# A change to a kernel

A Trainium2 kernel in raw Bass. Each change is traced through the code before it is run; then its result is given, and at the end why.

## The kernel

This version passes the check below. Parts that the changes do not touch are left out, as marked.

~~~python
from contextlib import ExitStack
import numpy as np
import concourse.bass as bass
from concourse import mybir
F32 = mybir.dt.float32
F32R = mybir.dt.float32r
I32 = mybir.dt.int32
ALU = mybir.AluOpType
ACT = mybir.ActivationFunctionType
P = 128
FEATURES = 26
VECTORS = FEATURES + 1
DIM = 128
BATCH = 2048
TILES = BATCH // P
TILES_PER_UNIT = 2
UNITS = TILES // TILES_PER_UNIT
UNIT = TILES_PER_UNIT * P
ONE_HOT = [1, 10, 13, 14, 15, 22, 0]
GATHERED = [f for f in range(FEATURES) if f not in ONE_HOT]
ONE_HOT_TABLES = len(ONE_HOT)
ORDER = [0] + [f + 1 for f in GATHERED] + [f + 1 for f in ONE_HOT]
TRANSPOSED = 1 + len(GATHERED)
PER_BANK = 4
BANKFULS = TRANSPOSED // PER_BANK
SLOT = 32
SAMPLES_PER_GROUP = P // SLOT
GROUPS = P // SAMPLES_PER_GROUP
UNIT_GROUPS = TILES_PER_UNIT * GROUPS
BATCH_GROUPS = 8
BATCHES = GROUPS // BATCH_GROUPS
ROW_STEP = VECTORS + 1
PAIR_J = VECTORS - 1
PAIR_K = (VECTORS - 1) // 2
PAIRS = VECTORS * (VECTORS - 1) // 2
PAIR_CHUNKS = 3
PAIR_ROWS = PAIRS // PAIR_CHUNKS
J_PER_CHUNK = PAIR_ROWS // PAIR_K
HIDDEN1 = 512
HIDDEN2 = 256
H1_CHUNKS = HIDDEN1 // P
H2_CHUNKS = HIDDEN2 // P
ONE_HOT_RING = 16
PREFILL = 8
BEFORE_SCORES = 10
def chunking(rows):
    chunks = -(-rows // P)
    while rows % chunks:
        chunks += 1
    return chunks, rows // chunks
def pair_rows():
    rows = []
    for c in range(PAIR_CHUNKS):
        js = range(c * J_PER_CHUNK, min((c + 1) * J_PER_CHUNK, PAIR_J))
        flat = [ROW_STEP * j + k for j in js for k in range(1, PAIR_K + 1)]
        rows += flat
    rows += [ROW_STEP * j + PAIR_K + 1 for j in range(PAIRS - PAIR_J * PAIR_K)]
    return [(x // VECTORS, x % VECTORS) for x in rows]
def top1_row_order():
    place = {}
    for n in range(VECTORS):
        for m in range(n + 1, VECTORS):
            place[n, m] = DIM + len(place)
    pairs = []
    for n, m in pair_rows():
        a, b = sorted((ORDER[n], ORDER[m]))
        pairs.append(place[a, b])
    return list(range(DIM)) + list(range(DIM + PAIRS, 2 * DIM + PAIRS)) + pairs
def dlrm_tower(nc, dense, ids, one_hot_ids, tables, w1, w2, mlp_columns, out):
    chunks_of, rows_of = zip(*(chunking(tables[f].shape[0]) for f in ONE_HOT))
    total_chunks = sum(chunks_of)
    first_chunk = [sum(chunks_of[:k]) for k in range(ONE_HOT_TABLES)]
    max_chunks = max(chunks_of)
    chunk_kinds = sorted(set(chunks_of))
    early = range(ONE_HOT_TABLES // 2 + 1)
    late = range(len(early), ONE_HOT_TABLES)
    dense_v = dense.rearrange("(p t) d -> p t d", t=TILES)
    ids_v = ids.rearrange("(p t) f -> p (t f)", t=TILES)
    out_v = out.rearrange("(p t) x -> p (t x)", t=TILES)
    w1_pairs = w1[2 * DIM :, :].rearrange("(c r) o -> r c o", r=PAIR_ROWS)
    products = nc.dram_tensor("products_scratch", [VECTORS * VECTORS, UNIT], F32).ap()
# ... lines 82 to 85 left out
    with ctx:
        def sb(name, shape, dt=F32):
            return ctx.enter_context(nc.sbuf_tensor(name, shape, dt))
        def pb(name, shape, dt=F32):
            return ctx.enter_context(nc.psum_tensor(name, shape, dt))
        def sem(name):
            return ctx.enter_context(nc.semaphore(name))
# ... lines 93 to 96 left out
        E = sb("E", [P, 2, TILES_PER_UNIT, P * SLOT])
        staging = E[:, 1, :, :].rearrange("p j x -> p (j x)").rearrange("p (c d) -> p c d", d=DIM)
        table_hi = sb("table_hi", [P, total_chunks, DIM], F32R)
        table_lo = sb("table_lo", [P, total_chunks, DIM], F32R)
        row_number_i = sb("row_number_i", [P, len(chunk_kinds), max_chunks], I32)
        row_number = sb("row_number", [P, len(chunk_kinds), max_chunks])
        ids_spread = sb("ids_spread", [P, 2, ONE_HOT_TABLES, UNIT], I32)
        one_hot = sb("one_hot", [P, ONE_HOT_RING, UNIT], F32R)
        prods = sb("prods", [P, VECTORS, UNIT_GROUPS])
        dense_t = sb("dense_t", [P, 2, SAMPLES_PER_GROUP, TILES_PER_UNIT, GROUPS])
        pairs_t = sb("pairs_t", [P, PAIR_CHUNKS, UNIT])
        w1_dense = sb("w1_dense", [P, HIDDEN1])
        w1_pair = sb("w1_pair", [P, PAIR_CHUNKS, HIDDEN1])
        w2_sb = sb("w2_sb", [P, H1_CHUNKS, HIDDEN2])
        columns = sb("columns", [P, H1_CHUNKS + 2 * H2_CHUNKS])
        b1_sb = columns[:, :H1_CHUNKS]
        b2_sb = columns[:, H1_CHUNKS : H1_CHUNKS + H2_CHUNKS]
# ... lines 114 to 134 left out
        hi_done = sem("hi_done")
        lo_done = sem("lo_done")
        row_number_done = sem("row_number_done")
        spread0_landed = sem("spread0_landed")
        spread_landed = sem("spread_landed")
        one_hot_ready = sem("one_hot_ready")
        one_hot_used = sem("one_hot_used")
        mlp_done = sem("mlp_done")
# ... lines 143 to 148 left out
        prods_stored = sem("prods_stored")
        pairs_landed = sem("pairs_landed")
        last_stored = sem("last_stored")
        last_landed = sem("last_landed")
        weights_landed = sem("weights_landed")
        w1_dense_ready = sem("w1_dense_ready")
        out_stored = sem("out_stored")
        WEIGHT_LOADS = 4
        HIDDEN = H1_CHUNKS + H2_CHUNKS
        ACC_MLP = HIDDEN + 1
        PER_UNIT = ONE_HOT_TABLES + ACC_MLP
        assert PER_UNIT % 2 == 0
        def is_unit(u, which):
            return isinstance(u, int) and u == which
        def uses_before(u):
            return (u - 1) * PER_UNIT + (ONE_HOT_TABLES + len(early))
        def lookup_use(u, k):
            if is_unit(u, 0):
                return k
            if is_unit(u, 1) and k in early:
                return ONE_HOT_TABLES + k
            if k in late:
                return uses_before(u) + (k - late.start)
            return uses_before(u - 1) + (len(late) + k + HIDDEN * (k >= 1) + (k >= 2))
        def mlp_use(u):
            if is_unit(u, UNITS - 1):
                return mlp_use(u - 1) + ACC_MLP
            return uses_before(u + 1) + (len(late) + (0 if is_unit(u, UNITS - 2) else 1))
        def any_unit(u):
            return u if isinstance(u, int) else 3
        def lookup_bank(u, k):
            return acc[lookup_use(any_unit(u), k) % 2]
        def mlp_bank(u, i):
            return acc[(mlp_use(any_unit(u)) + i) % 2]
        def scores_bank(u):
            return mlp_bank(u, HIDDEN + (0 if is_unit(u, UNITS - 2) else 1))
        READS = BATCHES * TILES_PER_UNIT // 2
        def e_out(q, j, n0, n):
            v = E[:, q, j, :].rearrange("p (g s n) -> p n s g", n=SLOT, s=SAMPLES_PER_GROUP)
            return v[:, n0 : n0 + n, :, :]
        def last_bank(j, i):
            return acc[(mlp_use(UNITS - 1) + j * ACC_MLP + i) % 2]
        def ahead(engine, count):
            if not isinstance(count, int):
                engine.compute_val(count)
            return count
        def wait(engine, semaphore, count):
            if not (isinstance(count, int) and count == 0):
                engine.wait_ge(semaphore, count)
        def all_units(engine, unit):
            unit(0, 0)
            with engine.Fori(0, UNITS // 2 - 1) as pair:
                for q in (1, 0):
                    unit(pair * 2 + (2 - q), q)
            unit(UNITS - 1, 1)
        block = ctx.enter_context(nc.Block())
        def load_pairs(engine, part, cols, landed):
            if part < PAIR_CHUNKS:
                j0 = part * J_PER_CHUNK
                j1 = min(j0 + J_PER_CHUNK, PAIR_J)
                dst = pairs_t[0 : (j1 - j0) * PAIR_K, part, cols]
                src = products_diag[j0:j1, 1 : PAIR_K + 1, cols]
            else:
                main = (PAIR_J - (PAIR_CHUNKS - 1) * J_PER_CHUNK) * PAIR_K
                dst = pairs_t[main:PAIR_ROWS, PAIR_CHUNKS - 1, cols]
                src = products_diag[0 : PAIR_ROWS - main, PAIR_K + 1, cols]
            engine.dma_start(dst, src).then_inc(landed, 16)
        def store_tile(engine, j, s, stored):
            engine.dma_start(
                products_store_tile[:, :, j, s, :],
                prods[s * SLOT : s * SLOT + VECTORS, :, j * GROUPS : (j + 1) * GROUPS],
            ).then_inc(stored, 16)
        def move_last_tile(engine, first, stored, landed):
            for b in range(2):
                engine.wait_ge(dots_read[b], UNITS * READS)
            engine.wait_ge(pairs_landed, UNITS * 64)
            for s in range(first, SAMPLES_PER_GROUP, 2):
                store_tile(engine, 1, s, stored)
            engine.wait_ge(prods_stored, UNITS * 64 + 32)
            engine.wait_ge(last_stored, 32)
            engine.wait_ge(acc_read, mlp_use(UNITS - 2) + H1_CHUNKS)
            for part in range(first, PAIR_CHUNKS + 1, 2):
                load_pairs(engine, part, slice(P, UNIT), landed)
        @block.gpsimd
        def _(pool):
            nc.gpsimd.memset(identity[:], 0.0).then_inc(identity_blank, 1)
            for kind, chunks in enumerate(chunk_kinds):
                nc.gpsimd.iota(
                    row_number_i[:, kind, :chunks], pattern=[[1, chunks]], base=0, channel_multiplier=chunks
                ).then_inc(iota_done, 1)
            pool.wait_ge(identity_blank, 1)
            nc.gpsimd.affine_select(
                out=identity[:], in_=identity[:], compare_op=ALU.not_equal, fill=1.0, base=0,
                pattern=[[-1, P]], channel_multiplier=1,
            ).then_inc(identity_ready, 1)
            pool.wait_ge(ids_landed, 16)
            def unit(u, q):
                nc.gpsimd.tensor_copy(
                    idx[:, q, :], ids_all[:, bass.ds(u * (TILES_PER_UNIT * FEATURES), TILES_PER_UNIT * FEATURES)]
                ).then_inc(idx_ready, 1)
                idx_count = ahead(pool, u + 1)
                for j in range(TILES_PER_UNIT):
                    for i, f in enumerate(GATHERED):
                        n = i + 1
                        if n == 1 or n % PER_BANK == 0:
                            pool.wait_ge(ids_landed, 16)
                            if j == 0 and n == 1:
                                pool.wait_ge(idx_ready, idx_count)
                            wait(pool, turned_done[j][n // PER_BANK], u)
                        col = j * FEATURES + f
                        pool.indirect_dma_start(
                            out=rows[:, j, n, :], out_offset=None, in_=tables[f],
                            in_offset=bass.IndirectOffsetOnAxis(ap=idx[:, q, col : col + 1], axis=0),
                        ).then_inc(rows_landed[j][n // PER_BANK], 16)
            all_units(pool, unit)
            move_last_tile(pool, 1, last_stored, last_landed)
        @block.sync
        def _(sp):
            sp.dma_start(ids_all[:], ids_v).then_inc(ids_landed, 16)
            def load_spread(u, q):
                if not (isinstance(u, int) and u < 2):
                    made_count = ahead(sp, (u - 1) * total_chunks)
                    last_count = ahead(sp, (u - 1) * 16)
                    sp.wait_ge(table_landed[0], 16)
                    sp.wait_ge(one_hot_ready, made_count)
                    sp.wait_ge(spread_landed, last_count)
                sp.dma_start(
                    ids_spread[:, q, :, :].rearrange("p k x -> p (k x)"),
                    one_hot_ids[bass.ds(u, 1), :].partition_broadcast(P),
                ).then_inc(spread0_landed if is_unit(u, 0) else spread_landed, 16)
            def load_dense(u):
                if not (is_unit(u, 0)):
                    turned_count = ahead(sp, u)
                    sp.wait_ge(table_landed[0], 16)
                    for j in range(TILES_PER_UNIT):
                        sp.wait_ge(turned_done[j][0], turned_count)
                sp.dma_start(
                    rows[:, :, 0, :], dense_v[:, bass.ds(u * TILES_PER_UNIT, TILES_PER_UNIT), :]
                ).then_inc(dense_landed, 16)
            def load_table(k):
                sp.dma_start(
                    staging[: rows_of[k], first_chunk[k] : first_chunk[k] + chunks_of[k], :],
                    tables[ONE_HOT[k]].rearrange("(r c) d -> r c d", c=chunks_of[k]),
                ).then_inc(table_landed[k], 16)
            load_table(0)
            load_spread(0, 0)
            load_table(1)
            load_dense(0)
            for k in range(2, ONE_HOT_TABLES):
                sp.wait_ge(table_landed[k - 2], 16)
                load_table(k)
            sp.wait_ge(table_landed[ONE_HOT_TABLES - 1], 16)
            load_spread(1, 1)
            sp.dma_start(
                w1_dense_parts[:], w1[0 : 2 * DIM, :].rearrange("(h p) o -> p h o", p=DIM)
            ).then_inc(weights_landed, 16)
            sp.dma_start(w1_pair[:PAIR_ROWS], w1_pairs).then_inc(weights_landed, 16)
            sp.dma_start(w2_sb[:], w2.rearrange("(c p) o -> p c o", p=P)).then_inc(weights_landed, 16)
            sp.dma_start(columns[:], mlp_columns).then_inc(weights_landed, 16)
            def unit(u, q):
                if not (is_unit(u, UNITS - 1)):
                    load_dense(u + 1)
                    load_spread(u + 2, q)
                if is_unit(u, UNITS - 1):
                    return last_unit()
                dots_count = ahead(sp, (u + 1) * READS)
                pairs_count = ahead(sp, u * 64)
                for b in range(2):
                    sp.wait_ge(dots_read[b], dots_count)
                wait(sp, pairs_landed, pairs_count)
                for s in range(SAMPLES_PER_GROUP):
                    sp.dma_start(
                        products_store[:, :, s, :], prods[s * SLOT : s * SLOT + VECTORS, :, :]
                    ).then_inc(prods_stored, 16)
                free_count = mlp_use(u - 1) + H1_CHUNKS if not (is_unit(u, 0)) else 0
                free_count = ahead(sp, free_count)
                sp.wait_ge(prods_stored, (u + 1) * 64)
                wait(sp, acc_read, free_count)
                for part in range(PAIR_CHUNKS + 1):
                    load_pairs(sp, part, slice(0, UNIT), pairs_landed)
            def last_unit():
                u = UNITS - 1
                for b in range(2):
                    sp.wait_ge(dots_read[b], u * READS + READS // 2)
                sp.wait_ge(pairs_landed, u * 64)
                for s in range(SAMPLES_PER_GROUP):
                    store_tile(sp, 0, s, prods_stored)
                sp.wait_ge(prods_stored, (u + 1) * 64)
                sp.wait_ge(acc_read, mlp_use(u - 1) + H1_CHUNKS)
                for part in range(PAIR_CHUNKS + 1):
                    load_pairs(sp, part, slice(0, P), pairs_landed)
                move_last_tile(sp, 0, prods_stored, pairs_landed)
            all_units(sp, unit)
            sp.wait_ge(acc_read, mlp_use(UNITS - 1) + TILES_PER_UNIT * ACC_MLP)
            sp.dma_start(out_v, y[:]).then_inc(out_stored, 16)
            sp.wait_ge(out_stored, 16)
        def tile_steps(u, j):
# ... lines 346 to 357 left out
            for g in range(BANKFULS):
# ... lines 359 to 361 left out
                if g == 1 and j == 1 and not is_unit(u, 0):
                    yield "scores", None
        def batch_quadrants(j, batch, b):
            g0 = j * GROUPS + batch * BATCH_GROUPS
            for s in range(SAMPLES_PER_GROUP):
                lo = s * SLOT
                src = dots[b][lo : lo + VECTORS, :, s * VECTORS : (s + 1) * VECTORS]
                dst = prods[lo : lo + VECTORS, :, g0 : g0 + BATCH_GROUPS].rearrange("p m g -> p g m")
                yield dst, src
        @block.scalar
        def _(act):
            def lookup_out(u, bank, q, k):
                act.wait_ge(one_hot_used, u * total_chunks + first_chunk[k] + chunks_of[k])
                n = TRANSPOSED + k
                for j in range(TILES_PER_UNIT):
                    dst = E[:, q, j, :].rearrange("p (g s n) -> p n s g", n=SLOT, s=SAMPLES_PER_GROUP)
                    last = nc.scalar.copy(
                        dst[:, n, :, :], bank[:, j * P : (j + 1) * P].rearrange("p (s g) -> p s g", g=GROUPS)
                    )
                last.then_inc(acc_read, 1)
            def turn_out(u, q, j, g):
                act.wait_ge(turned_done[j][g], u + 1)
                bank = (j * BANKFULS + g) % 2
                src = turned[bank][:, :, :].rearrange("p n (s g) -> p n s g", g=GROUPS)
                if g == 0:
                    nc.scalar.copy(dense_t[:, q, :, j, :], src[:, 0, :, :])
                nc.scalar.copy(e_out(q, j, g * PER_BANK, PER_BANK), src).then_inc(turned_read[bank], 1)
            def prologue_out(k):
                lookup_out(0, acc[k % 2], 0, k)
                if 1 <= k <= BANKFULS:
                    turn_out(0, 0, 0, k - 1)
            for k in range(ONE_HOT_TABLES):
                act.wait_ge(table_landed[k], 16)
                r, c, c0 = rows_of[k], chunks_of[k], first_chunk[k]
                nc.scalar.copy(
                    table_hi[:r, c0 : c0 + c, :], staging[:r, c0 : c0 + c, :]
                ).then_inc(hi_done, 1)
                if k >= 1:
                    prologue_out(k - 1)
            prologue_out(ONE_HOT_TABLES - 1)
            def hidden_out(u, done, bank, cols, after):
                act.wait_ge(weights_landed, 16 * WEIGHT_LOADS)
                n = cols.stop - cols.start
                for i in range(HIDDEN):
                    act.wait_ge(mlp_done, done + (i + 1))
                    src = bank(i)[:, :n]
                    if i < H1_CHUNKS:
                        last = nc.scalar.activation(h1[:, i, cols], src, ACT.Relu, bias=b1_sb[:, i : i + 1])
                    else:
                        c = i - H1_CHUNKS
                        if i == H1_CHUNKS:
                            wait(act, scores_done, u)
                        if n == UNIT:
                            dst = h2[:, c, :, :].rearrange("p j (s g) -> p s j g", g=GROUPS)
                            src = src.rearrange("p (s j g) -> p s j g", j=TILES_PER_UNIT, g=GROUPS)
                        else:
                            dst = h2[:, c, cols.start // P, :]
                        last = nc.scalar.activation(dst, src, ACT.Relu, bias=b2_sb[:, c : c + 1])
                    last.then_inc(acc_read, 1)
                    after(i)
            def score_out(done, bank, col, n):
                act.wait_ge(mlp_done, done + ACC_MLP)
                nc.scalar.copy(y[:, bass.ds(col, n)], bank[:, :n]).then_inc(acc_read, 1)
            def unit(u, q):
                def unit_score_out():
                    score_out((u - 1) * ACC_MLP, scores_bank(u - 1), (u - 1) * TILES_PER_UNIT, TILES_PER_UNIT)
                for j in range(TILES_PER_UNIT):
                    for kind, x in tile_steps(u, j):
                        if kind == "turn":
                            turn_out(u, q, j, x)
                        elif kind == "scores":
                            unit_score_out()
                        else:
                            to, k = x
                            lookup_out(to, lookup_bank(to, k), q if to is u else 1 - q, k)
                    if j == 0:
                        wait(act, prods_stored, u * 64)
                    for batch in range(0, BATCHES, 2):
                        act.wait_ge(dots_done[0], u * READS + ((j * BATCHES + batch) // 2 + 1))
                        for dst, src in batch_quadrants(j, batch, 0):
                            last = nc.scalar.copy(dst, src)
                        last.then_inc(dots_read[0], 1)
                    if j == 0 and not is_unit(u, 0):
                        hidden_out(
                            u - 1, (u - 1) * ACC_MLP, lambda i: mlp_bank(u - 1, i), slice(0, UNIT),
                            lambda i: turn_out(u, q, 1, i) if is_unit(u, UNITS - 1) and i < BANKFULS else None,
                        )
                    if j == 1 and is_unit(u, UNITS - 1):
                        unit_score_out()
            def last_mlp_out(j):
                done = (UNITS - 1 + j) * ACC_MLP
                hidden_out(
                    UNITS - 1 + j, done, lambda i: last_bank(j, i), slice(j * P, (j + 1) * P), lambda i: None
                )
                score_out(done, last_bank(j, ACC_MLP - 1), (UNITS - 1) * TILES_PER_UNIT + j, 1)
            all_units(act, unit)
            for j in range(TILES_PER_UNIT):
                last_mlp_out(j)
        one_hot_order = [(k, c) for k in range(ONE_HOT_TABLES) for c in range(chunks_of[k])]
        early_chunks = first_chunk[late.start]
        def ring_used(u, i):
            last = i - ONE_HOT_RING
            if last < 0:
                last = max(x for x in range(total_chunks) if x % ONE_HOT_RING == i) - total_chunks
            return u * total_chunks + last + 1
        @block.vector
        def _(dve):
            def one_hots(u, q, first, end):
                for i in range(first, end):
                    k, c = one_hot_order[i]
                    r = rows_of[k]
                    if not (is_unit(u, 0) and i < ONE_HOT_RING):
                        dve.wait_ge(one_hot_used, ring_used(u, i))
                    kind = chunk_kinds.index(chunks_of[k])
                    nc.vector.tensor_scalar(
                        one_hot[:r, i % ONE_HOT_RING, :], ids_spread[:r, q, k, :], row_number[:r, kind, c : c + 1],
                        None, ALU.is_equal,
                    ).then_inc(one_hot_ready, 1)
            def zero_pads(q):
                nc.vector.memset(
                    E[:, q, :, :].rearrange("p j (x n) -> p (j x) n", n=SLOT)[:, :, VECTORS:SLOT], 0.0
                ).then_inc(pads_zeroed, 1)
            def make_scores(mlps, read, tile):
                dve.wait_ge(acc_read, read)
                wait(dve, mlp_done, mlps * ACC_MLP)
                nc.vector.tensor_scalar(
                    scores[:, tile, :], h2[:, 0, tile, :], w3_sb[:, 0:1], None, ALU.mult
                ).then_inc(partial_scores_done, 1)
                dve.wait_ge(partial_scores_done, mlps + 1)
                nc.vector.scalar_tensor_tensor(
                    scores[:, tile, :], h2[:, 1, tile, :], w3_sb[:, 1:2], scores[:, tile, :], ALU.mult, ALU.add
                ).then_inc(scores_done, 1)
            nc.vector.memset(ones[:], 1.0).then_inc(ones_ready, 1)
            zero_pads(0)
            dve.wait_ge(iota_done, len(chunk_kinds))
            for kind, chunks in enumerate(chunk_kinds):
                nc.vector.tensor_copy(
                    row_number[:, kind, :chunks], row_number_i[:, kind, :chunks]
                ).then_inc(row_number_done, 1)
            dve.wait_ge(row_number_done, len(chunk_kinds))
            for k in range(ONE_HOT_TABLES):
                r, c, c0 = rows_of[k], chunks_of[k], first_chunk[k]
                dve.wait_ge(table_landed[k], 16)
                dve.wait_ge(hi_done, k + 1)
                nc.vector.tensor_tensor(
                    table_lo[:r, c0 : c0 + c, :], staging[:r, c0 : c0 + c, :],
                    table_hi[:r, c0 : c0 + c, :].bitcast(F32), ALU.subtract,
                ).then_inc(lo_done, 1)
                if k == 0:
                    dve.wait_ge(spread0_landed, 16)
                one_hots(0, 0, c0, c0 + c)
            dve.wait_ge(spread_landed, 16)
            one_hots(1, 1, 0, PREFILL)
            def unit(u, q):
                for j in range(TILES_PER_UNIT):
                    if j == 0 and is_unit(u, 0):
                        made = ONE_HOT_RING
                        one_hots(1, 1, PREFILL, made)
                    elif j == 0:
                        one_hots(u, q, early_chunks + PREFILL, total_chunks)
                        if not is_unit(u, UNITS - 1):
                            dve.wait_ge(spread_landed, (u + 1) * 16)
                            made = first_chunk[1]
                            one_hots(u + 1, 1 - q, 0, made)
                    else:
                        if not (is_unit(u, 0) or is_unit(u, UNITS - 1)):
                            one_hots(u + 1, 1 - q, made, made + BEFORE_SCORES)
                            made += BEFORE_SCORES
                        if not is_unit(u, 0):
                            make_scores(u - 1, mlp_use(u - 1) + HIDDEN, slice(0, TILES_PER_UNIT))
                        if not is_unit(u, UNITS - 1):
                            one_hots(u + 1, 1 - q, made, early_chunks)
                    if j == 0:
                        wait(dve, prods_stored, u * 64)
                    for batch in range(1, BATCHES, 2):
                        dve.wait_ge(dots_done[1], u * READS + ((j * BATCHES + batch) // 2 + 1))
                        for dst, src in batch_quadrants(j, batch, 1):
                            last = nc.vector.tensor_copy(dst, src)
                        last.then_inc(dots_read[1], 1)
                        if j == 1 and batch == 1 and not is_unit(u, UNITS - 1):
                            one_hots(u + 1, 1 - q, early_chunks, early_chunks + PREFILL)
                    if j == 0 and is_unit(u, 0):
                        dve.wait_ge(lo_done, ONE_HOT_TABLES)
                        zero_pads(1)
                        dve.wait_ge(weights_landed, 16 * WEIGHT_LOADS)
                        nc.vector.tensor_tensor(
                            w1_dense[:], w1_dense_parts[:, 0, :], w1_dense_parts[:, 1, :], ALU.add
                        ).then_inc(w1_dense_ready, 1)
            all_units(dve, unit)
            for j in range(TILES_PER_UNIT):
                make_scores(
                    UNITS - 1 + j, mlp_use(UNITS - 1) + j * ACC_MLP + HIDDEN, slice(j, j + 1)
                )
        @block.tensor
        def _(pe):
            def lookup(u, use, bank, k):
                c0 = first_chunk[k]
                if not (isinstance(use, int) and use < 2):
                    pe.wait_ge(acc_read, use - 1)
                for i in range(c0, c0 + chunks_of[k]):
                    r = rows_of[k]
                    pe.wait_ge(one_hot_ready, u * total_chunks + i + 1)
                    hot = one_hot[:r, i % ONE_HOT_RING, :]
                    nc.tensor.matmul(bank[:, :UNIT], table_hi[:r, i, :], hot, start=(i == c0), stop=False)
                    nc.tensor.matmul(
                        bank[:, :UNIT], table_lo[:r, i, :], hot, start=False, stop=(i == c0 + chunks_of[k] - 1)
                    ).then_inc(one_hot_used, 1)
            def turn(u, j, g):
                i = j * BANKFULS + g
                if g == 0:
                    pe.wait_ge(dense_landed, (u + 1) * 16)
                    pe.wait_ge(rows_landed[j][g], (u + 1) * (16 * (PER_BANK - 1)))
                else:
                    pe.wait_ge(rows_landed[j][g], (u + 1) * (16 * PER_BANK))
                wait(pe, turned_read[i % 2], u * BANKFULS + i // 2)
                for n in range(PER_BANK):
                    last = nc.tensor.transpose(
                        turned[i % 2][:, n, :], rows[:, j, g * PER_BANK + n, :], identity[:]
                    )
                last.then_inc(turned_done[j][g], 1)
            pe.wait_ge(identity_ready, 1)
            for k in range(ONE_HOT_TABLES):
                pe.wait_ge(lo_done, k + 1)
                lookup(0, k, acc[k % 2], k)
                if 1 <= k <= BANKFULS:
                    turn(0, 0, k - 1)
            pe.wait_ge(ones_ready, 1)
            def dot_products(u, q, j):
                if j == 0:
                    pe.wait_ge(acc_read, lookup_use(u, ONE_HOT_TABLES - 1) + 1)
                    pe.wait_ge(pads_zeroed, 1 if is_unit(u, 0) else 2)
                for b in range(2):
                    i = (j + 1) * BANKFULS
                    pe.wait_ge(turned_read[b], u * BANKFULS + (i + 1 - b) // 2)
                for batch in range(BATCHES):
                    b = batch % 2
                    wait(pe, dots_read[b], u * READS + (j * BATCHES + batch) // 2)
                    for x in range(BATCH_GROUPS):
                        at = (batch * BATCH_GROUPS + x) * P
                        four = E[:, q, j, at : at + P]
                        last = nc.tensor.matmul(
                            dots[b][: P - SLOT + VECTORS, x, : SAMPLES_PER_GROUP * VECTORS].rearrange(
                                "p (s m) -> p s m", m=VECTORS
                            ),
                            four[:, : P - SLOT + VECTORS],
                            four.rearrange("p (s m) -> p s m", m=SLOT)[:, :, :VECTORS],
                            start=True, stop=True,
                        )
                    last.then_inc(dots_done[b], 1)
            def hidden_layers(use, bank_of, pairs_count, dense_cols, cols, after):
                n = cols.stop - cols.start
                pe.wait_ge(w1_dense_ready, 1)
                pe.wait_ge(weights_landed, 16 * WEIGHT_LOADS)
                for i in range(H1_CHUNKS):
                    bank = bank_of(i)[:, :n]
                    pe.wait_ge(acc_read, use + (i - 1))
                    outs = slice(i * P, (i + 1) * P)
                    nc.tensor.matmul(bank, w1_dense[:, outs], dense_cols, start=True, stop=False)
                    if i == 0:
                        pe.wait_ge(pairs_landed, pairs_count)
                        if is_unit(pairs_count, UNITS * 64 + 32):
                            pe.wait_ge(last_landed, 32)
                    for c in range(PAIR_CHUNKS):
                        last = nc.tensor.matmul(
                            bank, w1_pair[:PAIR_ROWS, c, outs], pairs_t[:PAIR_ROWS, c, cols],
                            start=False, stop=(c == PAIR_CHUNKS - 1),
                        )
                    last.then_inc(mlp_done, 1)
                    after(i)
                for i in range(H2_CHUNKS):
                    bank = bank_of(H1_CHUNKS + i)[:, :n]
                    for c in range(H1_CHUNKS):
                        pe.wait_ge(acc_read, use + (max(c + 1, H1_CHUNKS - 1) if i == 0 else H1_CHUNKS))
                        last = nc.tensor.matmul(
                            bank, w2_sb[:, c, i * P : (i + 1) * P], h1[:, c, cols],
                            start=(c == 0), stop=(c == H1_CHUNKS - 1),
                        )
                    last.then_inc(mlp_done, 1)
                    after(H1_CHUNKS + i)
            def sum_scores(mlps, bank, tiles):
                pe.wait_ge(scores_done, mlps)
                for x, j in enumerate(tiles):
                    last = nc.tensor.matmul(bank[:, x : x + 1], scores[:, j, :], ones[:], start=True, stop=True)
                last.then_inc(mlp_done, 1)
            def unit(u, q):
                for j in range(TILES_PER_UNIT):
                    for kind, x in tile_steps(u, j):
                        if kind == "turn":
                            turn(u, j, x)
                        elif kind == "scores":
                            sum_scores(u, scores_bank(u - 1), range(TILES_PER_UNIT))
                        else:
                            to, k = x
                            lookup(to, lookup_use(to, k), lookup_bank(to, k), k)
                    dot_products(u, q, j)
                    if j == 0 and not is_unit(u, 0):
                        hidden_layers(
                            mlp_use(u - 1), lambda i: mlp_bank(u - 1, i), u * 64,
                            dense_t[:, 1 - q, :, :, :].rearrange("p s j g -> p (s j g)"), slice(0, UNIT),
                            lambda i: turn(u, 1, i) if is_unit(u, UNITS - 1) and i < BANKFULS else None,
                        )
                    if j == 1 and is_unit(u, UNITS - 1):
                        sum_scores(u, scores_bank(u - 1), range(TILES_PER_UNIT))
            all_units(pe, unit)
            for j in range(TILES_PER_UNIT):
                hidden_layers(
                    mlp_use(UNITS - 1) + j * ACC_MLP, lambda i: last_bank(j, i), UNITS * 64 + j * 32,
                    dense_t[:, 1, :, j, :], slice(j * P, (j + 1) * P), lambda i: None,
                )
                sum_scores(UNITS + j, last_bank(j, ACC_MLP - 1), range(j, j + 1))
def kernel(**inputs):
# ... lines 673 to 689 left out
    ap = {
        name: nc.dram_tensor(name, a.shape, mybir.dt.from_np(a.dtype), kind="ExternalInput").ap()
        for name, a in placed.items()
    }
    out = nc.dram_tensor("out", (BATCH, 1), F32, kind="ExternalOutput").ap()
# ... lines 695 to 701 left out
~~~

## The check

Each version is built for the chip and then run in the instruction-level simulator with its race detector on. The run must end, and the outputs must be finite and agree with the reference within bounds. A version can fail by a data race, a semaphore race, a deadlock, NaN or inf, wrong values, a read of memory that it has not written, or a refusal by the build. The simulator fills memory that was never written with NaN and refuses most reads of bytes that still belong to an earlier tile.

## Change 1, to the kernel above

~~~diff
--- before.py
+++ after.py
@@ -40,7 +40,7 @@
 HIDDEN2 = 256
 H1_CHUNKS = HIDDEN1 // P
 H2_CHUNKS = HIDDEN2 // P
-ONE_HOT_RING = 16
+ONE_HOT_RING = 12
 PREFILL = 8
 BEFORE_SCORES = 10
 def chunking(rows):
@@ -67,13 +67,14 @@
         pairs.append(place[a, b])
     return list(range(DIM)) + list(range(DIM + PAIRS, 2 * DIM + PAIRS)) + pairs
 def dlrm_tower(nc, dense, ids, one_hot_ids, tables, w1, w2, mlp_columns, out):
+    early = range(ONE_HOT_TABLES // 2 + 1)
+    late = range(len(early), ONE_HOT_TABLES)
     chunks_of, rows_of = zip(*(chunking(tables[f].shape[0]) for f in ONE_HOT))
     total_chunks = sum(chunks_of)
     first_chunk = [sum(chunks_of[:k]) for k in range(ONE_HOT_TABLES)]
+    early_chunks = first_chunk[late.start]
     max_chunks = max(chunks_of)
     chunk_kinds = sorted(set(chunks_of))
-    early = range(ONE_HOT_TABLES // 2 + 1)
-    late = range(len(early), ONE_HOT_TABLES)
     dense_v = dense.rearrange("(p t) d -> p t d", t=TILES)
     ids_v = ids.rearrange("(p t) f -> p (t f)", t=TILES)
     out_v = out.rearrange("(p t) x -> p (t x)", t=TILES)
@@ -100,13 +101,19 @@
         table_lo = sb("table_lo", [P, total_chunks, DIM], F32R)
         row_number_i = sb("row_number_i", [P, len(chunk_kinds), max_chunks], I32)
         row_number = sb("row_number", [P, len(chunk_kinds), max_chunks])
-        ids_spread = sb("ids_spread", [P, 2, ONE_HOT_TABLES, UNIT], I32)
+        ids_spread = [sb(f"ids_spread_{x}", [P, len(part), UNIT], I32) for x, part in (("early", early), ("late", late))]
         one_hot = sb("one_hot", [P, ONE_HOT_RING, UNIT], F32R)
         prods = sb("prods", [P, VECTORS, UNIT_GROUPS])
         dense_t = sb("dense_t", [P, 2, SAMPLES_PER_GROUP, TILES_PER_UNIT, GROUPS])
         pairs_t = sb("pairs_t", [P, PAIR_CHUNKS, UNIT])
+        pairs_hi = sb("pairs_hi", [P, PAIR_CHUNKS, UNIT], F32R)
+        pairs_lo = sb("pairs_lo", [P, PAIR_CHUNKS, UNIT], F32R)
         w1_dense = sb("w1_dense", [P, HIDDEN1])
-        w1_pair = sb("w1_pair", [P, PAIR_CHUNKS, HIDDEN1])
+        w1_pair_hi = sb("w1_pair_hi", [P, PAIR_CHUNKS, HIDDEN1], F32R)
+        w1_pair_lo = sb("w1_pair_lo", [P, PAIR_CHUNKS, HIDDEN1], F32R)
+        w1_pair = prods[:].rearrange("p m x -> p (m x)")[:PAIR_ROWS, : PAIR_CHUNKS * HIDDEN1].rearrange(
+            "p (c o) -> p c o", c=PAIR_CHUNKS
+        )
         w2_sb = sb("w2_sb", [P, H1_CHUNKS, HIDDEN2])
         columns = sb("columns", [P, H1_CHUNKS + 2 * H2_CHUNKS])
         b1_sb = columns[:, :H1_CHUNKS]
@@ -135,8 +142,7 @@
         hi_done = sem("hi_done")
         lo_done = sem("lo_done")
         row_number_done = sem("row_number_done")
-        spread0_landed = sem("spread0_landed")
-        spread_landed = sem("spread_landed")
+        spread_landed = [sem(f"spread_landed_{x}") for x in ("early", "late")]
         one_hot_ready = sem("one_hot_ready")
         one_hot_used = sem("one_hot_used")
         mlp_done = sem("mlp_done")
@@ -151,7 +157,10 @@
         last_stored = sem("last_stored")
         last_landed = sem("last_landed")
         weights_landed = sem("weights_landed")
-        w1_dense_ready = sem("w1_dense_ready")
+        w1_hi_done = sem("w1_hi_done")
+        w1_ready = sem("w1_ready")
+        pairs_hi_done = sem("pairs_hi_done")
+        pairs_ready = sem("pairs_ready")
         out_stored = sem("out_stored")
         WEIGHT_LOADS = 4
         HIDDEN = H1_CHUNKS + H2_CHUNKS
@@ -218,6 +227,19 @@
                 products_store_tile[:, :, j, s, :],
                 prods[s * SLOT : s * SLOT + VECTORS, :, j * GROUPS : (j + 1) * GROUPS],
             ).then_inc(stored, 16)
+        def pairs_hi_out(engine, mlps, cols):
+            if mlps_landed := (UNITS * 64 + 32 if is_unit(mlps, UNITS) else None):
+                engine.wait_ge(pairs_landed, mlps_landed)
+                engine.wait_ge(last_landed, 32)
+            else:
+                engine.wait_ge(pairs_landed, (mlps + 1) * 64)
+            nc.scalar.copy(pairs_hi[:PAIR_ROWS, :, cols], pairs_t[:PAIR_ROWS, :, cols]).then_inc(pairs_hi_done, 1)
+        def pairs_lo_out(engine, mlps, cols):
+            engine.wait_ge(pairs_hi_done, mlps + 1)
+            nc.vector.tensor_tensor(
+                pairs_lo[:PAIR_ROWS, :, cols], pairs_t[:PAIR_ROWS, :, cols],
+                pairs_hi[:PAIR_ROWS, :, cols].bitcast(F32), ALU.subtract,
+            ).then_inc(pairs_ready, 1)
         def move_last_tile(engine, first, stored, landed):
             for b in range(2):
                 engine.wait_ge(dots_read[b], UNITS * READS)
@@ -265,17 +287,16 @@
         @block.sync
         def _(sp):
             sp.dma_start(ids_all[:], ids_v).then_inc(ids_landed, 16)
-            def load_spread(u, q):
-                if not (isinstance(u, int) and u < 2):
-                    made_count = ahead(sp, (u - 1) * total_chunks)
-                    last_count = ahead(sp, (u - 1) * 16)
+            def load_spread(u, part):
+                if not is_unit(u, 0):
+                    made_count = ahead(sp, u * total_chunks if part else (u - 1) * total_chunks + early_chunks)
                     sp.wait_ge(table_landed[0], 16)
                     sp.wait_ge(one_hot_ready, made_count)
-                    sp.wait_ge(spread_landed, last_count)
+                first, tables_here = (late.start, len(late)) if part else (0, len(early))
                 sp.dma_start(
-                    ids_spread[:, q, :, :].rearrange("p k x -> p (k x)"),
-                    one_hot_ids[bass.ds(u, 1), :].partition_broadcast(P),
-                ).then_inc(spread0_landed if is_unit(u, 0) else spread_landed, 16)
+                    ids_spread[part][:].rearrange("p k x -> p (k x)"),
+                    one_hot_ids[bass.ds(u, 1), first * UNIT : (first + tables_here) * UNIT].partition_broadcast(P),
+                ).then_inc(spread_landed[part], 16)
             def load_dense(u):
                 if not (is_unit(u, 0)):
                     turned_count = ahead(sp, u)
@@ -293,22 +314,24 @@
             load_table(0)
             load_spread(0, 0)
             load_table(1)
+            load_spread(0, 1)
             load_dense(0)
             for k in range(2, ONE_HOT_TABLES):
                 sp.wait_ge(table_landed[k - 2], 16)
                 load_table(k)
             sp.wait_ge(table_landed[ONE_HOT_TABLES - 1], 16)
-            load_spread(1, 1)
+            load_spread(1, 0)
             sp.dma_start(
                 w1_dense_parts[:], w1[0 : 2 * DIM, :].rearrange("(h p) o -> p h o", p=DIM)
             ).then_inc(weights_landed, 16)
-            sp.dma_start(w1_pair[:PAIR_ROWS], w1_pairs).then_inc(weights_landed, 16)
+            sp.dma_start(w1_pair, w1_pairs).then_inc(weights_landed, 16)
             sp.dma_start(w2_sb[:], w2.rearrange("(c p) o -> p c o", p=P)).then_inc(weights_landed, 16)
             sp.dma_start(columns[:], mlp_columns).then_inc(weights_landed, 16)
             def unit(u, q):
                 if not (is_unit(u, UNITS - 1)):
+                    load_spread(u + 1, 1)
                     load_dense(u + 1)
-                    load_spread(u + 2, q)
+                    load_spread(u + 2, 0)
                 if is_unit(u, UNITS - 1):
                     return last_unit()
                 dots_count = ahead(sp, (u + 1) * READS)
@@ -398,6 +421,8 @@
                 ).then_inc(hi_done, 1)
                 if k >= 1:
                     prologue_out(k - 1)
+            act.wait_ge(weights_landed, 16 * WEIGHT_LOADS)
+            nc.scalar.copy(w1_pair_hi[:PAIR_ROWS], w1_pair).then_inc(w1_hi_done, 1)
             prologue_out(ONE_HOT_TABLES - 1)
             def hidden_out(u, done, bank, cols, after):
                 act.wait_ge(weights_landed, 16 * WEIGHT_LOADS)
@@ -434,13 +459,17 @@
                         else:
                             to, k = x
                             lookup_out(to, lookup_bank(to, k), q if to is u else 1 - q, k)
-                    if j == 0:
-                        wait(act, prods_stored, u * 64)
+                    if j == 0 and is_unit(u, 0):
+                        act.wait_ge(w1_ready, 1)
+                    elif j == 0:
+                        act.wait_ge(prods_stored, u * 64)
                     for batch in range(0, BATCHES, 2):
                         act.wait_ge(dots_done[0], u * READS + ((j * BATCHES + batch) // 2 + 1))
                         for dst, src in batch_quadrants(j, batch, 0):
                             last = nc.scalar.copy(dst, src)
                         last.then_inc(dots_read[0], 1)
+                        if j == 0 and batch == 0 and not is_unit(u, 0):
+                            pairs_hi_out(act, u - 1, slice(0, UNIT))
                     if j == 0 and not is_unit(u, 0):
                         hidden_out(
                             u - 1, (u - 1) * ACC_MLP, lambda i: mlp_bank(u - 1, i), slice(0, UNIT),
@@ -450,6 +479,7 @@
                         unit_score_out()
             def last_mlp_out(j):
                 done = (UNITS - 1 + j) * ACC_MLP
+                pairs_hi_out(act, UNITS - 1 + j, slice(j * P, (j + 1) * P))
                 hidden_out(
                     UNITS - 1 + j, done, lambda i: last_bank(j, i), slice(j * P, (j + 1) * P), lambda i: None
                 )
@@ -458,7 +488,6 @@
             for j in range(TILES_PER_UNIT):
                 last_mlp_out(j)
         one_hot_order = [(k, c) for k in range(ONE_HOT_TABLES) for c in range(chunks_of[k])]
-        early_chunks = first_chunk[late.start]
         def ring_used(u, i):
             last = i - ONE_HOT_RING
             if last < 0:
@@ -466,7 +495,7 @@
             return u * total_chunks + last + 1
         @block.vector
         def _(dve):
-            def one_hots(u, q, first, end):
+            def one_hots(u, first, end):
                 for i in range(first, end):
                     k, c = one_hot_order[i]
                     r = rows_of[k]
@@ -474,7 +503,8 @@
                         dve.wait_ge(one_hot_used, ring_used(u, i))
                     kind = chunk_kinds.index(chunks_of[k])
                     nc.vector.tensor_scalar(
-                        one_hot[:r, i % ONE_HOT_RING, :], ids_spread[:r, q, k, :], row_number[:r, kind, c : c + 1],
+                        one_hot[:r, i % ONE_HOT_RING, :],
+                        ids_spread[k in late][:r, k - late.start if k in late else k, :], row_number[:r, kind, c : c + 1],
                         None, ALU.is_equal,
                     ).then_inc(one_hot_ready, 1)
             def zero_pads(q):
@@ -507,30 +537,35 @@
                     table_lo[:r, c0 : c0 + c, :], staging[:r, c0 : c0 + c, :],
                     table_hi[:r, c0 : c0 + c, :].bitcast(F32), ALU.subtract,
                 ).then_inc(lo_done, 1)
-                if k == 0:
-                    dve.wait_ge(spread0_landed, 16)
-                one_hots(0, 0, c0, c0 + c)
-            dve.wait_ge(spread_landed, 16)
-            one_hots(1, 1, 0, PREFILL)
+                if k in (early.start, late.start):
+                    dve.wait_ge(spread_landed[k in late], 16)
+                one_hots(0, c0, c0 + c)
+            dve.wait_ge(weights_landed, 16 * WEIGHT_LOADS)
+            dve.wait_ge(w1_hi_done, 1)
+            nc.vector.tensor_tensor(
+                w1_pair_lo[:PAIR_ROWS], w1_pair, w1_pair_hi[:PAIR_ROWS].bitcast(F32), ALU.subtract
+            ).then_inc(w1_ready, 1)
+            dve.wait_ge(spread_landed[0], 2 * 16)
+            one_hots(1, 0, PREFILL)
             def unit(u, q):
                 for j in range(TILES_PER_UNIT):
                     if j == 0 and is_unit(u, 0):
                         made = ONE_HOT_RING
-                        one_hots(1, 1, PREFILL, made)
+                        one_hots(1, PREFILL, made)
                     elif j == 0:
-                        one_hots(u, q, early_chunks + PREFILL, total_chunks)
+                        one_hots(u, early_chunks + PREFILL, total_chunks)
                         if not is_unit(u, UNITS - 1):
-                            dve.wait_ge(spread_landed, (u + 1) * 16)
+                            dve.wait_ge(spread_landed[0], (u + 2) * 16)
                             made = first_chunk[1]
-                            one_hots(u + 1, 1 - q, 0, made)
+                            one_hots(u + 1, 0, made)
                     else:
                         if not (is_unit(u, 0) or is_unit(u, UNITS - 1)):
-                            one_hots(u + 1, 1 - q, made, made + BEFORE_SCORES)
+                            one_hots(u + 1, made, made + BEFORE_SCORES)
                             made += BEFORE_SCORES
                         if not is_unit(u, 0):
                             make_scores(u - 1, mlp_use(u - 1) + HIDDEN, slice(0, TILES_PER_UNIT))
                         if not is_unit(u, UNITS - 1):
-                            one_hots(u + 1, 1 - q, made, early_chunks)
+                            one_hots(u + 1, made, early_chunks)
                     if j == 0:
                         wait(dve, prods_stored, u * 64)
                     for batch in range(1, BATCHES, 2):
@@ -538,17 +573,20 @@
                         for dst, src in batch_quadrants(j, batch, 1):
                             last = nc.vector.tensor_copy(dst, src)
                         last.then_inc(dots_read[1], 1)
+                        if j == 0 and batch == 1 and not is_unit(u, 0):
+                            pairs_lo_out(dve, u - 1, slice(0, UNIT))
                         if j == 1 and batch == 1 and not is_unit(u, UNITS - 1):
-                            one_hots(u + 1, 1 - q, early_chunks, early_chunks + PREFILL)
+                            dve.wait_ge(spread_landed[1], (u + 2) * 16)
+                            one_hots(u + 1, early_chunks, early_chunks + PREFILL)
                     if j == 0 and is_unit(u, 0):
                         dve.wait_ge(lo_done, ONE_HOT_TABLES)
                         zero_pads(1)
-                        dve.wait_ge(weights_landed, 16 * WEIGHT_LOADS)
                         nc.vector.tensor_tensor(
                             w1_dense[:], w1_dense_parts[:, 0, :], w1_dense_parts[:, 1, :], ALU.add
-                        ).then_inc(w1_dense_ready, 1)
+                        ).then_inc(w1_ready, 1)
             all_units(dve, unit)
             for j in range(TILES_PER_UNIT):
+                pairs_lo_out(dve, UNITS - 1 + j, slice(j * P, (j + 1) * P))
                 make_scores(
                     UNITS - 1 + j, mlp_use(UNITS - 1) + j * ACC_MLP + HIDDEN, slice(j, j + 1)
                 )
@@ -608,9 +646,9 @@
                             start=True, stop=True,
                         )
                     last.then_inc(dots_done[b], 1)
-            def hidden_layers(use, bank_of, pairs_count, dense_cols, cols, after):
+            def hidden_layers(use, bank_of, mlps, dense_cols, cols, after):
                 n = cols.stop - cols.start
-                pe.wait_ge(w1_dense_ready, 1)
+                pe.wait_ge(w1_ready, 2)
                 pe.wait_ge(weights_landed, 16 * WEIGHT_LOADS)
                 for i in range(H1_CHUNKS):
                     bank = bank_of(i)[:, :n]
@@ -618,14 +656,14 @@
                     outs = slice(i * P, (i + 1) * P)
                     nc.tensor.matmul(bank, w1_dense[:, outs], dense_cols, start=True, stop=False)
                     if i == 0:
-                        pe.wait_ge(pairs_landed, pairs_count)
-                        if is_unit(pairs_count, UNITS * 64 + 32):
-                            pe.wait_ge(last_landed, 32)
+                        pe.wait_ge(pairs_ready, mlps + 1)
                     for c in range(PAIR_CHUNKS):
-                        last = nc.tensor.matmul(
-                            bank, w1_pair[:PAIR_ROWS, c, outs], pairs_t[:PAIR_ROWS, c, cols],
-                            start=False, stop=(c == PAIR_CHUNKS - 1),
-                        )
+                        pairs_of = [(w1_pair_hi, pairs_hi), (w1_pair_lo, pairs_hi), (w1_pair_hi, pairs_lo)]
+                        for w, x in pairs_of:
+                            last = nc.tensor.matmul(
+                                bank, w[:PAIR_ROWS, c, outs], x[:PAIR_ROWS, c, cols],
+                                start=False, stop=(c == PAIR_CHUNKS - 1 and x is pairs_lo),
+                            )
                     last.then_inc(mlp_done, 1)
                     after(i)
                 for i in range(H2_CHUNKS):
@@ -656,7 +694,7 @@
                     dot_products(u, q, j)
                     if j == 0 and not is_unit(u, 0):
                         hidden_layers(
-                            mlp_use(u - 1), lambda i: mlp_bank(u - 1, i), u * 64,
+                            mlp_use(u - 1), lambda i: mlp_bank(u - 1, i), u - 1,
                             dense_t[:, 1 - q, :, :, :].rearrange("p s j g -> p (s j g)"), slice(0, UNIT),
                             lambda i: turn(u, 1, i) if is_unit(u, UNITS - 1) and i < BANKFULS else None,
                         )
@@ -665,7 +703,7 @@
             all_units(pe, unit)
             for j in range(TILES_PER_UNIT):
                 hidden_layers(
-                    mlp_use(UNITS - 1) + j * ACC_MLP, lambda i: last_bank(j, i), UNITS * 64 + j * 32,
+                    mlp_use(UNITS - 1) + j * ACC_MLP, lambda i: last_bank(j, i), UNITS - 1 + j,
                     dense_t[:, 1, :, j, :], slice(j * P, (j + 1) * P), lambda i: None,
                 )
                 sum_scores(UNITS + j, last_bank(j, ACC_MLP - 1), range(j, j + 1))
~~~

### Trace

1. The hunks in order.
   - `ONE_HOT_RING` goes from 16 to 12.
   - `early`, `late` and `early_chunks` move to the top.
   - `ids_spread` becomes two single buffers (early, late). New tiles are `pairs_hi`, `pairs_lo`, `w1_pair_hi` and `w1_pair_lo`. `w1_pair` becomes a view of `prods`.
   - `spread_landed` becomes two semaphores. `w1_hi_done`, `w1_ready`, `pairs_hi_done` and `pairs_ready` are new.
   - Helpers `pairs_hi_out` and `pairs_lo_out` are added.
   - `load_spread` gets new waits and a part index. Its calls in the prologue and `unit` change.
   - ScalarE gets a prologue copy, a `w1_ready` wait and `pairs_hi_out` calls.
   - VectorE gets part waits, the `w1_pair_lo` subtraction and `pairs_lo_out` calls.
   - TensorE does three F32R products per pair chunk and waits on `w1_ready` 2 and `pairs_ready`.

2. Space. Removed: ids 14336 - 7168 = 7168 B, ring 4 × 1024 = 4096 B, `w1_pair` 6144 B, together 17408. Added: pairs 2 × 3072 and w1 2 × 6144, together 18432. The growth is 1024 B per partition. `total_chunks` and lines 114 to 134 are not printed, so no total can be formed.

3. View shape. `GROUPS` = 128/4 = 32 and `UNIT_GROUPS` = 64, so `prods` holds 27 × 64 = 1728 floats. The view takes 3 × 512 = 1536 on 117 partitions. It fits and stays contiguous.

4. Are early ids overwritten too soon? `load_spread(1, 0)` waits `one_hot_ready` >= early_chunks, exactly the last early one-hot of unit 0. At u=3, issued in unit 1, the wait is 2·total + early_chunks, the last early one-hot of unit 2. Late: `load_spread(1, 1)` waits total, and in unit u it waits (u+1)·total, the end of unit u. Every overwrite follows its last reader.

5. Do the landing counts match? Early: units 0 and 1 give 32, which the prologue awaits with `2 * 16`. In unit u VectorE needs unit u+1's ids and waits (u+2)·16. That load was issued in unit u-1. Late: the wait (u+2)·16 for unit u+1 matches loads 0..u+1. Can a later load meet an earlier wait? The next load needs one-hots made after that wait, so no. Dropping `last_count` loses nothing. At u=6 the early load addresses row 8, as `load_spread(u + 2, q)` did. The input's shape is in lines left out, and the row index has not moved.

6. Can SP block for ever? In unit 0 it awaits total for the late load, then total + early_chunks for the early load of unit 2. VectorE makes the latter with `one_hots(1, made, early_chunks)` in unit 0, j=1, before the last `dots_read`. The late load it needs afterwards, `spread_landed[1]` >= 32, is issued before the blocking early one. In unit 3 the late load awaits 4·total, made in j=0 by `one_hots(u, early_chunks + PREFILL, total_chunks)`. The pairs that j=0 needs were loaded in SP's unit 2. No cycle appears.

7. Prologue cycle? ScalarE awaits all weights before `prologue_out(6)`. SP issues weights after all tables and early_chunks one-hots. Those need ring slots freed by TensorE lookups, which need `acc_read` k-1 at table k. For early tables the largest k is 3, and `prologue_out(k-1)` runs inside the loop before the weights wait. The chain ends.

8. Ring of 12. Unit 0 indices 0..11 are unguarded, and 12 awaits use of index 0. For unit 1, `ring_used` takes the largest previous x with x % 12 == i, which is the real occupant of that slot. In a middle unit the BEFORE_SCORES run reaches first_chunk[1]+9 and needs index first_chunk[1]-3 used. That is table 0, whose use number uses_before(u)+3 precedes `mlp_use(u-1)` = uses_before(u)+4. The prefill after j=1's first odd batch reaches early_chunks+7 and needs early_chunks-5, an early lookup from the steps before those dots.

9. Unit 0, j=0 now prepares only 12 one-hots of unit 1 instead of 16. Could TensorE need a thirteenth before the j=0 dots? That depends on `tile_steps` and the chunk counts, which are left out. Of the next unit's tables, lookup numbering puts only table 0 ahead of the j=0 dots in a middle unit. A hang would need table 0 to exceed 12 chunks, or more tables placed there in unit 0. No printed line shows either.

10. `w1_pair` life. The DMA writes it and `weights_landed` 64 precedes both readers. VectorE also awaits `w1_hi_done`. ScalarE's first `prods` write awaits `w1_ready` 1, which covers both reads. VectorE's first write, batch 1 of unit 0, has no direct wait on its own subtraction. Is that an unordered read then write? The kernel does wait on its own `lo_done` before `zero_pads(1)`, so the question matters. Between lie the `one_hots(1, 0, PREFILL)` instructions. If TensorE's unit 0 steps look up table 0 of unit 1, it awaits `one_hot_ready` > total before `dots_done[1]`. VectorE's queue is strict FIFO by the Trainium skill's ScalarE/VectorE queue statement. The hazard the Vector engine page measures is a read after a write, whereas here an old read precedes a new write. The exact step is in the unseen `tile_steps`. The printed order gives a plausible close but not a complete one.

11. `pairs_t` to `pairs_hi` and `pairs_lo`. ScalarE awaits `pairs_landed` (mlps+1)·64: 64 in unit 1, 448 in unit 7, 512 for the first last tile, then 544 plus `last_landed` 32. `move_last_tile` itself awaits 512 first, so the 512 wait is not ambiguous. VectorE awaits `pairs_hi_done` mlps+1, and TensorE awaits `pairs_ready` mlps+1. The increments run 1..9 in order.

12. Reuse. SP reloads `pairs_t` after `acc_read` >= mlp_use(u-1)+4, hence after those matmuls, hence after `pairs_ready`. `pairs_hi` is rewritten after ScalarE's own `mlp_done` waits of the previous MLP. `pairs_lo` is rewritten after the `pairs_hi_done` that follows those. Both are covered.

13. Does ScalarE's new wait close a cycle in unit u? It stands after batch 0's `dots_read`. SP's unit u-1 loads need the previous unit's dots, `prods_stored` and mlp_use(u-2)+4, all earlier. At the tail VectorE does lo(7), scores(7), lo(8), scores(8), matching TensorE's order.

14. Operands. F32R pairs with F32R; tiles are written as F32R by ScalarE and VectorE, like `table_hi` and `table_lo`. Both subtraction inputs start at partition 0. The dense FP32 matmul starts the bank; nine products add, and `stop` falls only on chunk 2's `pairs_lo`. hi·hi + lo·hi + hi·lo omits only lo·lo, which is tiny. All 117 rows are written: 104 + 13 in chunk 2.

15. `w1_ready`: VectorE increments for `w1_pair_lo` and then `w1_dense`. ScalarE needs 1 and TensorE needs 2, from one in-order engine. The weights wait removed before the dense sum now stands earlier on the same queue.

16. Weighing. No printed line fails with certainty. The possible faults are the VectorE reuse of `prods` in step 10, then a hang over 12 prepared one-hots in step 9, then space. The riskiest new access is the first `prods` write over `w1_pair`. `act.wait_ge(w1_ready, 1)` closes it for ScalarE, and queue order, probably with the one-hot chain, closes it for VectorE. A pass is forecast.

Verdict before the run: it passes the check (chance of passing: 77 in 100).

### Result

The version failed with a data race.

~~~text
RaceCondition: Single-core race (core 0)
WRITE(prods) without proper synchronization with prior op READ(prods) which is DVE instruction #70, but this WRITE is only synchronized with DVE instructions through #69.
Prior Instruction I-1442 : DVE TensorTensor wait:S[w1_hi_done]>=1 out=[dt.float32r@w1_pair_lo_set:[[1536, 117], [1, 1536]]] in=[dt.float32@prods_set:[[1728, 117], [1, 1536]], dt.float32@w1_pair_hi_set:[[1536, 117], [1, 1536]]] op=AluOpType.subtract  update:S[w1_ready]++1
Current Instruction I-1469 : DVE TensorCopy wait:S[dots_done1]>=1 out=[dt.float32@prods_set+8:[[1728, 27], [1, 8], [64, 27]]] in=[dt.float32@dots1_set:[[1024, 27], [128, 8], [1, 27]]] 
~~~

## Why change 1 failed

Another version passed the same check. Against the failing version:

~~~diff
--- before.py
+++ after.py
@@ -566,8 +566,10 @@
                             make_scores(u - 1, mlp_use(u - 1) + HIDDEN, slice(0, TILES_PER_UNIT))
                         if not is_unit(u, UNITS - 1):
                             one_hots(u + 1, made, early_chunks)
-                    if j == 0:
-                        wait(dve, prods_stored, u * 64)
+                    if j == 0 and is_unit(u, 0):
+                        dve.wait_ge(w1_ready, 1)
+                    elif j == 0:
+                        dve.wait_ge(prods_stored, u * 64)
                     for batch in range(1, BATCHES, 2):
                         dve.wait_ge(dots_done[1], u * READS + ((j * BATCHES + batch) // 2 + 1))
                         for dst, src in batch_quadrants(j, batch, 1):
~~~

`w1_pair` is a view of `prods`. VectorE reads it in the subtraction into `w1_pair_lo` (I-1442, DVE #70), which does `.then_inc(w1_ready, 1)`. In unit 0, j=0, batch 1, VectorE writes `prods` with `nc.vector.tensor_copy(dst, src)` (I-1469). The only wait there is `dots_done[1]` >= 1, because `wait(dve, prods_stored, u * 64)` emits nothing at 0.

TensorE reaches that count through `lo_done`, unit 0's `one_hot_ready`, `acc_read` >= 7 and `turned_read`. None follows the subtraction. #69 is likely unit 0's last one-hot. The message supplies the deciding rule: queue order on VectorE does not order a later write after an earlier read; a semaphore chain or an explicit drain must.

The repair adds `dve.wait_ge(w1_ready, 1)` before the batch loop in unit 0. The subtraction is the only earlier increment, so the wait orders the pair and cures the race.

A chip is probably unharmed (not run). The Trainium skill's PSUM page calls that queue strict FIFO, and its VectorE page measures only read-after-write hazards, removed by one intervening Vector op. Here 12 one-hots, `PREFILL` and then up to `made`, lie between. The VectorE page states no rule for a write after a read, while the message demands a wait there.

On a chip. Only the checker objects to this; by the code and the pages no harm to the result on a chip follows (not run).

The trace in hindsight. Step 10 went wrong. It found the exact pair, "has no direct wait on its own subtraction", then closed it by strict FIFO and a supposed one-hot chain. It assumed that queue order satisfies the race detector and that TensorE awaits a unit 1 one-hot before batch 1.

The printed waits of `dot_products(0, 0, 0)` already carry no such link: `acc_read` >= 7 ends at ScalarE's prologue, `pads_zeroed` >= 1 is met by VectorE's `zero_pads(0)` before the subtraction, `turned_read` comes before ScalarE's `w1_ready` wait, and `dots_read[1]` is 0 for batch 1. The diff gave ScalarE `act.wait_ge(w1_ready, 1)` and left VectorE's `wait(dve, prods_stored, u * 64)` alone. The kernel's own-engine waits, such as `dve.wait_ge(partial_scores_done, mlps + 1)`, also showed that own-queue order is not relied on.

Step 16 repeated the error as "queue order, probably with the one-hot chain". Step 9's possible hang is not in the passing version, which keeps the ring of 12 and ends. The other recounted numbers hold.

To carry over. When a buffer's first contents become a view of a buffer that is later overwritten, check for each overwriting engine a semaphore chain from every reader of the view, including readers on that same engine, for which an explicit drain serves too. In raw code under this race detector, VectorE's queue order is not such a chain.
